# A change to a kernel

A Trainium2 kernel in raw Bass. Each change is traced through the code before it is run; then its result is given, and at the end why.

## The inputs

From the reference program:

~~~python
kernel_name = 'mk_seq_preln_d1_jaxref_r8_b5dda9'
_drawn_inputs = setup_inputs
def setup_inputs(seed: int=0):
    np.random.seed(seed)
    _w = jnp.asarray
    def _L0_attn_setup():
        import jax, jax.numpy as jnp
        import numpy as np
        B, S, D = (2, 256, 256)
        H = 16
        HD = D // H
        key = jax.random.key(seed)
        k1, k2, k3, k4, k5 = jax.random.split(key, 5)
        x = jax.random.normal(k1, (B, S, D), dtype=jnp.bfloat16)
        W_qkv = (jax.random.normal(k2, (D, 3 * D), dtype=jnp.float32) * (1.0 / np.sqrt(D))).astype(jnp.bfloat16)
        b_qkv = (jax.random.normal(k3, (3 * D,), dtype=jnp.float32) * 0.02).astype(jnp.bfloat16)
        W_out = (jax.random.normal(k4, (D, D), dtype=jnp.float32) * (1.0 / np.sqrt(D))).astype(jnp.bfloat16)
        b_out = (jax.random.normal(k5, (D,), dtype=jnp.float32) * 0.02).astype(jnp.bfloat16)
        return {'x': x, 'W_qkv': W_qkv, 'b_qkv': b_qkv, 'W_out': W_out, 'b_out': b_out}
    _L0_attn_in = _L0_attn_setup()
    def _L0_ffn_setup():
        import jax, jax.numpy as jnp
        import numpy as np
        DIM = 256
        HID = 704
        ZERO_POINT = 128.0
        def _qlinear(x, wq, scale):
            W = (wq.astype(jnp.float32) - ZERO_POINT) * scale[:, None]
            return jnp.einsum('bsd,hd->bsh', x, W)
        key = jax.random.key(seed)
        ks = jax.random.split(key, 7)
        B, S = (4, 256)
        sg = jax.random.uniform(ks[1], (HID,)) * (0.02 / np.sqrt(DIM)) + 0.0001
        su = jax.random.uniform(ks[3], (HID,)) * (0.02 / np.sqrt(DIM)) + 0.0001
        sd = jax.random.uniform(ks[5], (DIM,)) * (0.02 / np.sqrt(HID)) + 0.0001
        return {'x': jax.random.normal(ks[0], (B, S, DIM), dtype=jnp.float32), 'wq_gate': jax.random.randint(ks[2], (HID, DIM), 0, 32, dtype=jnp.int32), 's_gate': sg, 'wq_up': jax.random.randint(ks[4], (HID, DIM), 0, 32, dtype=jnp.int32), 's_up': su, 'wq_down': jax.random.randint(ks[6], (DIM, HID), 0, 32, dtype=jnp.int32), 's_down': sd}
    _L0_ffn_in = _L0_ffn_setup()
    _d = {'L0_attn_x': _L0_attn_in['x'], 'L0_attn_W_qkv': _L0_attn_in['W_qkv'], 'L0_attn_b_qkv': _L0_attn_in['b_qkv'], 'L0_attn_W_out': _L0_attn_in['W_out'], 'L0_attn_b_out': _L0_attn_in['b_out'], 'L0_ffn_wq_gate': _L0_ffn_in['wq_gate'], 'L0_ffn_s_gate': _L0_ffn_in['s_gate'], 'L0_ffn_wq_up': _L0_ffn_in['wq_up'], 'L0_ffn_s_up': _L0_ffn_in['s_up'], 'L0_ffn_wq_down': _L0_ffn_in['wq_down'], 'L0_ffn_s_down': _L0_ffn_in['s_down']}
    _x0 = _d['L0_attn_x']
    _d['L0_attn_x'] = jax.random.normal(jax.random.fold_in(jax.random.key(seed), 1), (4, 512, 256), dtype=_x0.dtype)
    del _x0
    return _d
def setup_inputs(seed=0):
    import zlib
    import numpy as np
    out = dict(_drawn_inputs(seed))
    spreads = {}
    factors = {'L0_attn_b_out': 2.936, 'L0_ffn_s_gate': 8.0, 'L0_ffn_s_up': 8.0, 'L0_ffn_s_down': 8.0}
    for name, (base, spread) in spreads.items():
        noise = np.random.default_rng([zlib.crc32(name.encode()), seed]).standard_normal(out[name].shape)
        drawn = base * np.exp(spread * noise) if base else spread * noise
        out[name] = jnp.asarray(drawn.astype(out[name].dtype))
    for name, factor in factors.items():
        out[name] = (out[name] * factor).astype(out[name].dtype)
    return out
~~~

## The kernel

This version passes the check below.

~~~python
import concourse.bass as bass
from concourse import mybir
from contextlib import ExitStack
def preln_attention_ffn(nc, x, w_qkv, b_qk, b_v, w_out, b_out, wq_gate, wq_up, wq_down, s_gate, s_gate_rest,
                        s_up, s_up_rest, s_down, out):
    f32, bf16, i32 = mybir.dt.float32, mybir.dt.bfloat16, mybir.dt.int32
    ALU, ACT, AX = mybir.AluOpType, mybir.ActivationFunctionType, mybir.AxisListType
    B, S, D = x.shape
    H = 16
    HD = D // H
    HID = wq_gate.shape[1]
    P = 128
    KT = D // P
    QT = S // P
    GH = 4
    G = H // GH
    U = G * QT
    HT = (HID + P - 1) // P
    HP = [min(P, HID - P * i) for i in range(HT)]
    ZERO_POINT = 128.0
    EPS = 1e-5
    SCALE = float(HD) ** -0.5
    MASKED = -1.0e30
    FOLD = 16
    PARTS = 3
    HALVES = [[(0, 4, 4)], [(0, 4, 2)], [(0, 2, 1), (2, 2, 1)], [(0, 2, 1), (2, 2, 1)]]
    FIRST_HALF = [0, 1, 2, 4]
    NGH = 6
    NH = G * NGH
    RING = 2
    AHEAD = 2 * QT
    COLS = [GH * P * (qt + 1) for qt in range(QT)]
    COL0 = [sum(COLS[:qt]) for qt in range(QT)]
    XQ = 4
    QK = (("K0", 1, 0, 2, D), ("Q0", 0, 0, 0, 0), ("K1", 1, 1, 3, D + P), ("Q1", 0, 1, 1, P))
    PJ = 1 + len(QK) + 2
    MIX_USES = ["OT", "W0", "W1", "FT"]
    KEY_LOADS = 16 * GH
    FFN_LOADS = 16 * 9
    ATTN_LOADS = 16 * 4
    LAG_MAX = 1
    LAG_EXP = 2
    LAG_SUM = 4
    LAG_SCALE = 5
    LAG_TRANSPOSE = 5
    LAG_PV = 7
    LAG = 8
    START = 12
    AT = {"OT": 11, "W0": 12, "W1": 12, "norm2": 13, "FT": 13, "silu0": 4, "silu1": 10, "y0": 12, "y1": 15,
          "whole": 0, "hi": 1, "mid": 4, "lo": 8, "down": 9}
    OWN_GATE_AT = {14: (0,), 15: (1,)}
    OWN_GATES = sum(len(steps) for steps in OWN_GATE_AT.values())
    GATE_AT = {0: (2,), 1: (3,), 2: (4,), 3: (5,), 4: (6,), 5: (7,), 6: (8,), 7: (9,), 8: (10,), 9: (11,)}
    DOWN_AT = {6: (0,), 7: (1,), 8: (2,), 9: (3,), 10: (4,), 11: (5,), 12: (6,), 13: (7,), 14: (8, 9), 15: (10, 11)}
    KEYS_AT = {0: (0,), 1: (1,), 3: (2,), 5: (3,)}
    SUBTRACT_BY_POOL = ((3,), (3,), (3,), (3,))
    DIVIDE_BY_POOL = ((), (), (), ())
    HALF = S // 2
    HQ = QT // 2
    TAIL_BANKS = 4
    def use(b, name):
        return len(MIX_USES) * b + MIX_USES.index(name)
    with ExitStack() as ctx:
        def sb(name, shape, dt):
            return ctx.enter_context(nc.sbuf_tensor(name, shape, dt))
        def pb(name, shape, dt):
            return ctx.enter_context(nc.psum_tensor(name, shape, dt))
        def sem(name):
            return ctx.enter_context(nc.semaphore(name))
        x_sb = sb("x_sb", [P, B * QT, D], bf16)
        xn = sb("xn", [P, B * QT, D], bf16)
        wqkv = sb("wqkv", [P, KT, 3 * D], bf16)
        wout = sb("wout", [P, KT, D], bf16)
        bias_qk = sb("bias_qk", [P, 4], bf16)
        bias_v = sb("bias_v", [P, D], bf16)
        bias_out = sb("bias_out", [P, D], bf16)
        sdown = sb("sdown", [P, D], f32)
        sgate = sb("sgate", [P, HT], f32)
        sup = sb("sup", [P, HT], f32)
        ident = sb("ident", [P, P], bf16)
        mask = sb("mask", [P, GH, P], bf16)
        half = sb("half", [P, QT], f32)
        stats = sb("stats", [P, QT, 6], f32)
        meanvar = sb("meanvar", [P, QT, 2], f32)
        mean_r = sb("mean_r", [P, QT], bf16)
        var_r = sb("var_r", [P, QT], bf16)
        veps = sb("veps", [P, QT], bf16)
        dev = sb("dev", [P, QT], bf16)
        rdev = sb("rdev", [P, QT], f32)
        centred = sb("centred", [P, QT, D], bf16)
        xnT = sb("xnT", [P, KT, S], bf16)
        x1T = sb("x1T", [P, KT, S], bf16)
        q_dense = sb("q_dense", [P, 2, B * S], bf16)
        k_dense = sb("k_dense", [P, 2, B * S], bf16)
        k_alone = sb("k_alone", [P, H, S], bf16)
        v_all = sb("v_all", [P, B * QT, D], bf16)
        probs = sb("probs", [P, 2, sum(COLS)], bf16)
        probsT = sb("probsT", [P, sum(COLS) // P, P], bf16)
        top = sb("top", [P, AHEAD, GH], bf16)
        total = sb("total", [P, AHEAD, GH], bf16)
        rtotal = sb("rtotal", [P, AHEAD, GH], f32)
        o_all = sb("o_all", [P, B * QT, D], bf16)
        oT = sb("oT", [P, KT, S], bf16)
        p_sb = sb("p_sb", [P, QT, D], bf16)
        wg_i = sb("wg_i", [P, KT, HID], i32)
        wu_i = sb("wu_i", [P, KT, HID], i32)
        wd_i = sb("wd_i", [P, HT, D], i32)
        wg = sb("wg", [P, PARTS, KT, HID], bf16)
        wu = sb("wu", [P, PARTS, KT, HID], bf16)
        wg_f = wg_i[:, :, :].bitcast(f32)
        wu_f = wu_i[:, :, :].bitcast(f32)
        wd = wd_i[:, :, :].bitcast(f32)
        gate = sb("gate", [P, 2, HT, HALF], f32)
        up = sb("up", [P, 2, HT, HALF], f32)
        y_out = sb("y_out", [P, B * QT, D], f32)
        ps_s = pb("ps_s", [P, RING, 2, S], f32)
        ps_o = pb("ps_o", [P, S], f32)
        ps_x = pb("ps_x", [P, S], f32)
        ps_g = pb("ps_g", [P, 2, HALF], f32)
        ps_y = pb("ps_y", [P, HQ, D], f32)
        ps_t = ps_x[:, :].bitcast(bf16)
        in_x0 = sem("in_x0")
        in_x = sem("in_x")
        in_w = sem("in_w")
        in_attn = sem("in_attn")
        in_ffn = sem("in_ffn")
        in_keys = [sem(f"in_keys{g}") for g in range(G)]
        blank = sem("blank")
        consts = sem("consts")
        zeroed = sem("zeroed")
        spare = sem("spare")
        ln_stat = sem("ln_stat")
        ln_var = sem("ln_var")
        ln_round = sem("ln_round")
        ln_eps = sem("ln_eps")
        ln_dev = sem("ln_dev")
        ln_recip = sem("ln_recip")
        ln_centred = sem("ln_centred")
        ln_done = sem("ln_done")
        proj_ready = sem("proj_ready")
        proj_read = sem("proj_read")
        x_ready = sem("x_ready")
        x_read = sem("x_read")
        v_ready = sem("v_ready")
        qk_ready = sem("qk_ready")
        scores_ready = sem("scores_ready")
        scores_out = sem("scores_out")
        top_done = sem("top_done")
        diff_ready = sem("diff_ready")
        pool_diff_ready = sem("pool_diff_ready")
        exp_done = sem("exp_done")
        total_done = sem("total_done")
        recip_done = sem("recip_done")
        probs_ready = sem("probs_ready")
        pool_probs_ready = sem("pool_probs_ready")
        in_probsT = [sem(f"in_probsT{i}") for i in range(XQ)]
        unit_done = sem("unit_done")
        o_out = sem("o_out")
        p_biased = sem("p_biased")
        x1_ready = sem("x1_ready")
        w_whole = sem("w_whole")
        w_rest = sem("w_rest")
        wd_whole = sem("wd_whole")
        gu_ready = sem("gu_ready")
        gu_read = sem("gu_read")
        silu_done = sem("silu_done")
        hid_ready = sem("hid_ready")
        y_ready = sem("y_ready")
        y_read = sem("y_read")
        y_done = sem("y_done")
        stored = sem("stored")
        passed = sem("passed")
        def wait(eng, sem, value):
            if not isinstance(value, int) or value > 0:
                eng.wait_ge(sem, value)
        def wait_apart(eng, sem, value):
            if not isinstance(value, int) or value > 0:
                eng.wait_ge(sem, value)
                eng.sem_inc(passed, 1)
        def in_turns(eng, turn, beside, before=lambda *_: None):
            def place(b, t):
                def at(back):
                    i = t - back
                    if isinstance(b, int) and ((b == 0 and i < 0) or (b == B - 1 and i >= U)):
                        return None
                    return b + i // U, i % U
                return at
            for t in range(START):
                turn(place(0, t))
            for w in range(U):
                before(0, w, False)
                turn(place(0, START + w))
                beside(0, w, False)
            with eng.Fori(1, B - 1) as b:
                for w in range(U):
                    before(b, w, True)
                    turn(place(b, START + w))
                    beside(b, w, True)
            for w in range(U):
                before(B - 1, w, True)
                turn(place(B - 1, START + w))
                beside(B - 1, w, True)
        def shared(b, u):
            per_batch = [bool(DIVIDE_BY_POOL[v % QT]) for v in range(U)]
            return sum(per_batch) * b + sum(per_batch[:u + 1])
        def unit_cols(u):
            qt = u % QT
            return probs[:, (u // QT) % 2, COL0[qt]:COL0[qt] + COLS[qt]]
        def unit_heads(u):
            return unit_cols(u).rearrange("p (h k) -> p h k", h=GH)
        def tile_of(buf, b, t):
            return buf[:, bass.ds(QT * b + t, 1), :].rearrange("p a d -> p (a d)")
        proj_banks = [ps_x[:, :]] + [ps_s[:, j // 2, j % 2, :] for j in range(len(QK))] + [
            ps_g[:, :, :].rearrange("p j s -> p (j s)"), ps_y[:, :, :].rearrange("p q d -> p (q d)")]
        def gate_up_bank(n, tail):
            m = (n - OWN_GATES + 1) % TAIL_BANKS if tail else 0
            if m == 0:
                return ps_g[:, :, :]
            return ps_s[:, (m - 1) // 2, (m - 1) % 2, :].rearrange("p (j s) -> p j s", j=2)
        block = ctx.enter_context(nc.Block())
        @block.sync
        def _(sp):
            def load_keys(b, g):
                t, r = divmod(g * GH * HD, P)
                wait_apart(sp, qk_ready, 4 * b + 2 * t + 1)
                for j in range(GH):
                    rows = slice(r + HD * j, r + HD * (j + 1))
                    sp.dma_start(k_alone[rows, GH * g + j, :],
                                 k_dense[rows, t, bass.ds(S * b, S)]).then_inc(in_keys[g], 16)
            def transpose_probs(b, u):
                qt = u % QT
                c = COL0[qt] // P
                wait_apart(sp, unit_done, U * b + u + 1 - XQ + AHEAD)
                wait_apart(sp, probs_ready, U * b + u + 1)
                if DIVIDE_BY_POOL[qt]:
                    wait_apart(sp, pool_probs_ready, shared(b, u))
                sp.dma_start_transpose(out=probsT[:, c:c + COLS[qt] // P, :],
                                       in_=unit_cols(u)).then_inc(in_probsT[u % XQ], 16)
            ov = out.rearrange("b (t p) d -> p b t d", p=P)
            def store(b, i):
                wait_apart(sp, y_done, 2 * b + i + 1)
                sp.dma_start(ov[:, bass.ds(b, 1), HQ * i:HQ * (i + 1), :].rearrange("p a t d -> p (a t) d"),
                             y_out[:, bass.ds(QT * b + HQ * i, HQ), :]).then_inc(stored, 16)
            def attention_turn(at):
                if at(LAG_TRANSPOSE):
                    transpose_probs(*at(LAG_TRANSPOSE))
            def beside(b, w, ffn):
                if not isinstance(b, int) or b < B - 1:
                    for g in KEYS_AT.get(w, ()):
                        wait_apart(sp, scores_ready, NH * b + NGH * (g + 1))
                        load_keys(b + 1, g)
                for i in range(2):
                    if ffn and w == min(AT[f"y{i}"] + 1, U - 1):
                        store(b - 1, i)
            xv = x.rearrange("b (t p) d -> p (b t) d", p=P)
            sp.dma_start(x_sb[:, 0:QT, :], xv[:, 0:QT, :]).then_inc(in_x0, 16)
            sp.dma_start(wqkv[:, :, :], w_qkv.rearrange("(k p) n -> p k n", p=P)).then_inc(in_w, 16)
            sp.dma_start(x_sb[:, QT:B * QT, :], xv[:, QT:B * QT, :]).then_inc(in_x, 16)
            sp.dma_start(wout[:, :, :], w_out.rearrange("(k p) n -> p k n", p=P)).then_inc(in_attn, 16)
            for dst, src in ((wg_i, wq_gate), (wu_i, wq_up)):
                sp.dma_start(dst[:, :, :], src.rearrange("(k p) h -> p k h", p=P)).then_inc(in_ffn, 16)
            sp.dma_start(wd_i[:, 0:HT - 1, :],
                         wq_down[0:P * (HT - 1), :].rearrange("(t p) d -> p t d", p=P)).then_inc(in_ffn, 16)
            sp.dma_start(wd_i[0:HP[-1], HT - 1, :], wq_down[P * (HT - 1):HID, :]).then_inc(in_ffn, 16)
            sp.wait_ge(zeroed, 1)
            for g in range(G):
                load_keys(0, g)
            in_turns(sp, attention_turn, beside)
            store(B - 1, 0)
            store(B - 1, 1)
            sp.wait_ge(stored, 16 * 2 * B)
        @block.gpsimd
        def _(pool):
            def deviation(k):
                pool.wait_ge(ln_eps, k + 1)
                pool.tensor_tensor(dev[:, :], veps[:, :], half[:, :], ALU.pow).then_inc(ln_dev, 1)
            def bias_values(b):
                pool.wait_ge(proj_read, PJ * (b + 2))
                v = v_all[:, bass.ds(QT * b, QT), :]
                pool.tensor_tensor(v, v, bias_v[:, :].unsqueeze(1).to_broadcast([P, QT, D]),
                                   ALU.add).then_inc(v_ready, 1)
            def hidden(b, i):
                pool.wait_ge(silu_done, 2 * b + i + 1)
                pool.tensor_tensor(gate[:, i, :, :], gate[:, i, :, :], up[:, i, :, :], ALU.mult).then_inc(hid_ready, 1)
            def add_residual(b, i):
                y = y_out[:, bass.ds(QT * b + HQ * i, HQ), :]
                pool.wait_ge(y_read, 2 * b + i + 2)
                pool.tensor_tensor(y, y, x_sb[:, bass.ds(QT * b + HQ * i, HQ), :], ALU.add).then_inc(y_done, 1)
            def rests(part):
                for j, (rest, w) in enumerate(((wg_f, wg), (wu_f, wu))):
                    pool.wait_ge(w_whole, 2 * (part + 1) + j + 1)
                    pool.tensor_tensor(rest, rest, w[:, part, :, :], ALU.subtract).then_inc(w_rest, 1)
            def subtract_max(b, u):
                wait_apart(pool, top_done, U * b + u + 1)
                for h in SUBTRACT_BY_POOL[u % QT]:
                    v = unit_heads(u)[:, h, :]
                    done = pool.tensor_scalar(v, v, top[:, u % AHEAD, h:h + 1], None, ALU.subtract)
                done.then_inc(pool_diff_ready, 1)
            def divide_by_sum(b, u):
                wait_apart(pool, recip_done, U * b + u + 1)
                for h in DIVIDE_BY_POOL[u % QT]:
                    v = unit_heads(u)[:, h, :]
                    done = pool.tensor_scalar(v, v, rtotal[:, u % AHEAD, h:h + 1], None, ALU.mult)
                done.then_inc(pool_probs_ready, 1)
            def attention_turn(at):
                if at(LAG_MAX):
                    subtract_max(*at(LAG_MAX))
                if at(LAG_SCALE) and DIVIDE_BY_POOL[at(LAG_SCALE)[1] % QT]:
                    divide_by_sum(*at(LAG_SCALE))
            def before(b, w, ffn):
                if w == AT["norm2"]:
                    deviation(b + B)
            def beside(b, w, ffn):
                for part, name in enumerate(("hi", "mid")):
                    if not ffn and w == AT[name] + 1:
                        rests(part)
                for i in range(2):
                    if ffn and w == AT[f"silu{i}"]:
                        hidden(b - 1, i)
                    if ffn and w == AT[f"y{i}"]:
                        add_residual(b - 1, i)
            pool.memset(half[:, :], 0.5).then_inc(blank, 1)
            pool.memset(ident[:, :], 0.0).then_inc(blank, 1)
            pool.memset(mask[:, :, :], 0.0).then_inc(blank, 1)
            pool.wait_ge(blank, 3)
            pool.affine_select(out=ident[:, :], in_=ident[:, :], compare_op=ALU.not_equal, fill=1.0, base=0,
                               pattern=[[-1, P]], channel_multiplier=1).then_inc(consts, 1)
            pool.affine_select(out=mask[:, :, :], in_=mask[:, :, :], compare_op=ALU.is_ge, fill=MASKED, base=0,
                               pattern=[[0, GH], [-1, P]], channel_multiplier=1).then_inc(consts, 1)
            pool.memset(k_alone[:, :, :].rearrange("p h s -> p (h s)").bitcast(f32), 0.0).then_inc(zeroed, 1)
            deviation(0)
            pool.wait_ge(in_attn, ATTN_LOADS)
            with pool.Fori(0, B - 1) as b:
                deviation(b + 1)
                bias_values(b)
            bias_values(B - 1)
            in_turns(pool, attention_turn, beside, before)
            for i in range(2):
                add_residual(B - 1, i)
        @block.scalar
        def _(act):
            def blocks_out(value, dst):
                act.wait_ge(x_ready, value + 1)
                nc.scalar.copy(dst[:, :, :].rearrange("p k s -> p (k s)"), ps_t).then_inc(x_read, 1)
            def projections_out(b):
                act.wait_ge(proj_ready, PJ * b + 1)
                nc.scalar.copy(xnT[:, :, :].rearrange("p k s -> p (k s)"), ps_t).then_inc(proj_read, 1)
                for j, (_, key, t, _, _) in enumerate(QK, 1):
                    act.wait_ge(proj_ready, PJ * b + j + 1)
                    nc.scalar.copy((q_dense, k_dense)[key][:, t, bass.ds(S * b, S)], proj_banks[j]).then_inc(proj_read, 1)
                for i in range(2):
                    j = 1 + len(QK) + i
                    act.wait_ge(proj_ready, PJ * b + j + 1)
                    nc.scalar.copy(v_all[:, bass.ds(QT * b + 2 * i, 2), :],
                                   proj_banks[j].rearrange("p (t d) -> p t d", t=2)).then_inc(proj_read, 1)
            def projection_out(b, i):
                if i == 0:
                    act.wait_ge(x1_ready, b + 1)
                act.wait_ge(x_ready, use(b, f"W{i}") + 1)
                nc.scalar.copy(p_sb[:, 2 * i:2 * i + 2, :],
                               ps_x[:, :].rearrange("p (t d) -> p t d", t=2)).then_inc(x_read, 1)
            def scores_to_sbuf(b, u):
                qt = u % QT
                w = P * (qt + 1)
                act.wait_ge(unit_done, U * b + u + 1)
                for i, (h0, nh, per_bank) in enumerate(HALVES[qt]):
                    k = FIRST_HALF[qt] + i
                    act.wait_ge(scores_ready, NH * b + NGH * (u // QT) + k + 1)
                    src = ps_s[:, k % RING, 0:nh // per_bank, 0:per_bank * w]
                    dst = unit_cols(u)[:, w * h0:w * (h0 + nh)].rearrange("p (a k) -> p a k", a=nh // per_bank)
                    nc.scalar.copy(dst, src).then_inc(scores_out, 1)
            def exponentials(b, u):
                act.wait_ge(diff_ready, U * b + u + 1)
                act.wait_ge(pool_diff_ready, U * b + u + 1)
                nc.scalar.activation(unit_cols(u), unit_cols(u), ACT.Exp, scale=SCALE).then_inc(exp_done, 1)
            def gate_up_out(b, n, tail):
                i, t = divmod(n, HT)
                h = HP[t]
                bank = gate_up_bank(n, tail)
                if t == 0:
                    act.wait_ge(y_ready, 2 * b + i + 1)
                act.wait_ge(gu_ready, 2 * HT * b + n + 1)
                nc.scalar.activation(gate[0:h, i, t, :], bank[0:h, 0, :], ACT.Copy, scale=sgate[0:h, t:t + 1])
                nc.scalar.activation(up[0:h, i, t, :], bank[0:h, 1, :], ACT.Copy,
                                     scale=sup[0:h, t:t + 1]).then_inc(gu_read, 1)
            def silu(b, i):
                act.wait_ge(gu_read, 2 * HT * b + HT * (i + 1) + 1)
                nc.scalar.activation(gate[:, i, :, :], gate[:, i, :, :], ACT.Silu).then_inc(silu_done, 1)
            def whole_weights(w):
                for j, (src, whole, dst) in enumerate(((wg_i, wg_f, wg), (wu_i, wu_f, wu))):
                    if w == AT["whole"]:
                        nc.scalar.activation(whole, src[:, :, :], ACT.Copy, bias=-ZERO_POINT).then_inc(w_whole, 1)
                    for part, name in enumerate(("hi", "mid", "lo")):
                        if w == AT[name]:
                            if part == 0:
                                act.wait_ge(w_whole, j + 1)
                            else:
                                act.wait_ge(w_rest, 2 * (part - 1) + j + 1)
                            nc.scalar.copy(dst[:, part, :, :], whole).then_inc(w_whole, 1)
                if w == AT["down"]:
                    nc.scalar.activation(wd[:, 0:HT - 1, :], wd_i[:, 0:HT - 1, :], ACT.Copy,
                                         bias=-ZERO_POINT).then_inc(wd_whole, 1)
                    nc.scalar.activation(wd[0:HP[-1], HT - 1, :], wd_i[0:HP[-1], HT - 1, :], ACT.Copy,
                                         bias=-ZERO_POINT).then_inc(wd_whole, 1)
            def attention_turn(at):
                if at(0):
                    scores_to_sbuf(*at(0))
                if at(LAG_EXP):
                    exponentials(*at(LAG_EXP))
            def beside(b, w, ffn):
                if not ffn:
                    whole_weights(w)
                if w == AT["OT"]:
                    blocks_out(use(b, "OT"), oT)
                for i in range(2):
                    if w == AT[f"W{i}"]:
                        projection_out(b, i)
                    if ffn and w == AT[f"silu{i}"]:
                        silu(b - 1, i)
                if w == AT["FT"]:
                    blocks_out(use(b, "FT"), x1T)
            def before(b, w, ffn):
                for n in OWN_GATE_AT.get(w, ()):
                    gate_up_out(b, n, False)
                for n in GATE_AT.get(w, ()) if ffn else ():
                    gate_up_out(b - 1, n, False)
            act.dma_start(bias_qk[:, :], b_qk).then_inc(in_attn, 16)
            act.dma_start(bias_v[:, :], b_v.partition_broadcast(P)).then_inc(in_attn, 16)
            act.dma_start(bias_out[:, :], b_out.partition_broadcast(P)).then_inc(in_attn, 16)
            act.dma_start(sdown[:, :], s_down.partition_broadcast(P)).then_inc(in_ffn, 16)
            for dst, src, rest in ((sgate, s_gate, s_gate_rest), (sup, s_up, s_up_rest)):
                act.dma_start(dst[:, 0:HT - 1], src).then_inc(in_ffn, 16)
                act.dma_start(dst[0:HP[-1], HT - 1:HT], rest).then_inc(in_ffn, 16)
            act.sem_inc(scores_out, RING)
            act.sem_inc(gu_read, 1)
            act.sem_inc(proj_read, PJ)
            act.sem_inc(x_read, 1)
            with act.Fori(0, B) as b:
                projections_out(b)
            act.wait_ge(in_ffn, FFN_LOADS)
            act.wait_ge(spare, 2)
            in_turns(act, attention_turn, beside, before)
            for n in range(OWN_GATES, 2 * HT):
                gate_up_out(B - 1, n, True)
                if n % HT == HT - 1:
                    silu(B - 1, n // HT)
        @block.vector
        def _(dve):
            def layernorm(k, b, fold=1):
                wait_apart(dve, ln_done, QT * k)
                for t in range(QT):
                    nc.vector.bn_stats(stats[:, t, :], tile_of(x_sb, b, t)).then_inc(ln_stat, 1)
                wait_apart(dve, ln_stat, QT * (k + 1))
                for t in range(QT):
                    nc.vector.bn_aggr(meanvar[:, t, :], stats[:, t, :]).then_inc(ln_var, 1)
                dve.wait_ge(ln_var, QT * (k + 1))
                nc.vector.tensor_copy(var_r[:, :], meanvar[:, :, 1]).then_inc(ln_round, 1)
                nc.vector.tensor_copy(mean_r[:, :], meanvar[:, :, 0]).then_inc(ln_round, 1)
                dve.wait_ge(ln_round, 2 * (k + 1))
                nc.vector.tensor_scalar(veps[:, :], var_r[:, :], EPS, None, ALU.add).then_inc(ln_eps, 1)
                for t in range(QT):
                    nc.vector.tensor_scalar(centred[:, t, :], tile_of(x_sb, b, t), mean_r[:, t:t + 1], None,
                                            ALU.subtract).then_inc(ln_centred, 1)
                dve.wait_ge(ln_dev, k + 1)
                nc.vector.reciprocal(rdev[:, :], dev[:, :]).then_inc(ln_recip, 1)
                wait_apart(dve, ln_centred, QT * (k + 1))
                dve.wait_ge(ln_recip, k + 1)
                for t in range(QT):
                    nc.vector.tensor_scalar(tile_of(xn, b, t).rearrange("p (r a) -> p r a", r=fold),
                                            centred[:, t, :].rearrange("p (a r) -> p r a", r=fold),
                                            rdev[:, t:t + 1], None, ALU.mult).then_inc(ln_done, 1)
            def bias_queries_keys(b):
                for j, (_, key, t, col, _) in enumerate(QK, 1):
                    v = (q_dense, k_dense)[key][:, t, bass.ds(S * b, S)]
                    dve.wait_ge(proj_read, PJ * (b + 1) + j + 1)
                    nc.vector.tensor_scalar(v, v, bias_qk[:, col:col + 1], None, ALU.add).then_inc(qk_ready, 1)
            def find_max(b, u):
                k = FIRST_HALF[u % QT] + len(HALVES[u % QT])
                dve.wait_ge(scores_out, RING + NH * b + NGH * (u // QT) + k)
                for h in range(GH):
                    v = unit_heads(u)[:, h, :]
                    done = nc.vector.tensor_scalar(v, v, 1.0, MASKED, ALU.mult, ALU.max,
                                                   accum_out=top[:, u % AHEAD, h:h + 1])
                done.then_inc(top_done, 1)
            def subtract_max(b, u):
                dve.wait_ge(top_done, U * b + u + 1)
                for h in range(GH):
                    if h in SUBTRACT_BY_POOL[u % QT]:
                        continue
                    v = unit_heads(u)[:, h, :]
                    done = nc.vector.tensor_scalar(v, v, top[:, u % AHEAD, h:h + 1], None, ALU.subtract)
                done.then_inc(diff_ready, 1)
            def sum_exponentials(b, u):
                dve.wait_ge(exp_done, U * b + u + 1)
                for h in range(GH):
                    v = unit_heads(u)[:, h, :]
                    done = nc.vector.tensor_scalar(v, v, 1.0, 0.0, ALU.mult, ALU.add,
                                                   accum_out=total[:, u % AHEAD, h:h + 1])
                done.then_inc(total_done, 1)
            def invert_sum(b, u):
                dve.wait_ge(total_done, U * b + u + 1)
                nc.vector.reciprocal(rtotal[:, u % AHEAD, :], total[:, u % AHEAD, :]).then_inc(recip_done, 1)
            def divide_by_sum(b, u):
                dve.wait_ge(recip_done, U * b + u + 1)
                for h in range(GH):
                    if h in DIVIDE_BY_POOL[u % QT]:
                        continue
                    v = unit_heads(u)[:, h, :]
                    done = nc.vector.tensor_scalar(v, v, rtotal[:, u % AHEAD, h:h + 1], None, ALU.mult)
                done.then_inc(probs_ready, 1)
            def heads_out(b, u):
                g = u // QT
                w = GH * HD
                dve.wait_ge(unit_done, U * b + u + 1 + AHEAD)
                nc.vector.tensor_copy(o_all[:, bass.ds(QT * b, QT), w * g:w * (g + 1)],
                                      ps_o[:, 0:QT * w].rearrange("p (t c) -> p t c", t=QT)).then_inc(o_out, 1)
            def attention_turn(at):
                if at(LAG) and at(LAG)[1] % QT == QT - 1:
                    heads_out(*at(LAG))
                if at(LAG_SUM):
                    sum_exponentials(*at(LAG_SUM))
                if at(LAG_MAX):
                    find_max(*at(LAG_MAX))
                if at(LAG_SUM):
                    invert_sum(*at(LAG_SUM))
                if at(LAG_MAX):
                    subtract_max(*at(LAG_MAX))
                if at(LAG_SUM):
                    divide_by_sum(*at(LAG_SUM))
            def residual(b):
                dve.wait_ge(x_read, use(b, "W1") + 2)
                nc.vector.tensor_tensor(p_sb[:, :, :], p_sb[:, :, :],
                                        bias_out[:, :].unsqueeze(1).to_broadcast([P, QT, D]), ALU.add).then_inc(p_biased, 1)
                v = x_sb[:, bass.ds(QT * b, QT), :]
                dve.wait_ge(p_biased, b + 1)
                nc.vector.tensor_tensor(v, v, p_sb[:, :, :], ALU.add).then_inc(x1_ready, 1)
            def second_norm(k, b):
                wait_apart(dve, x1_ready, b + 2)
                layernorm(k, b)
            def finish_half(b, i):
                y = y_out[:, bass.ds(QT * b + HQ * i, HQ), :]
                dve.wait_ge(y_ready, 2 * b + i + 3)
                nc.vector.tensor_tensor(y, ps_y[:, :, :], sdown[:, :].unsqueeze(1).to_broadcast([P, HQ, D]),
                                        ALU.mult).then_inc(y_read, 1)
            def beside(b, w, ffn):
                for i in range(2):
                    if ffn and w == AT[f"y{i}"]:
                        finish_half(b - 1, i)
            def before(b, w, ffn):
                if w == AT["norm2"]:
                    residual(b)
                    second_norm(b + B, b)
            nc.vector.memset(gate[HP[-1]:P, :, HT - 1, :], 0.0).then_inc(spare, 1)
            nc.vector.memset(up[HP[-1]:P, :, HT - 1, :], 0.0).then_inc(spare, 1)
            dve.sem_inc(o_out, 1)
            dve.sem_inc(x1_ready, 1)
            dve.sem_inc(y_read, 1)
            dve.wait_ge(in_x0, 16)
            layernorm(0, 0, FOLD)
            dve.wait_ge(in_attn, ATTN_LOADS)
            dve.wait_ge(in_x, 16)
            with dve.Fori(0, B - 1) as b:
                layernorm(b + 1, b + 1, FOLD)
                bias_queries_keys(b)
            bias_queries_keys(B - 1)
            dve.wait_ge(in_ffn, FFN_LOADS)
            in_turns(dve, attention_turn, beside, before)
            for i in range(2):
                dve.wait_ge(silu_done, 2 * B - 1 + i)
                nc.vector.tensor_tensor(gate[:, i, :, :], gate[:, i, :, :], up[:, i, :, :], ALU.mult).then_inc(hid_ready, 1)
            finish_half(B - 1, 0)
            finish_half(B - 1, 1)
        @block.tensor
        def _(pe):
            def transpose_blocks(src, b):
                for k in range(KT):
                    for t in range(QT):
                        done = nc.tensor.transpose(ps_t[:, S * k + P * t:S * k + P * (t + 1)],
                                                   tile_of(src, b, t)[:, P * k:P * k + P], ident[:, :])
                return done
            def rows_times(bank, lhsT, rhs, i):
                for a in range(2):
                    t = 2 * i + a
                    for k in range(KT):
                        done = nc.tensor.matmul(bank[:, D * a:D * a + D], lhsT[:, k, P * t:P * t + P], rhs(k),
                                                start=(k == 0), stop=(k == KT - 1))
                return done
            def project(b):
                pe.wait_ge(ln_done, QT * (b + 1))
                pe.wait_ge(proj_read, PJ * b + 1)
                transpose_blocks(xn, b).then_inc(proj_ready, 1)
                pe.wait_ge(proj_read, PJ * (b + 1) + 1)
                for j, (*_, col) in enumerate(QK, 1):
                    for k in range(KT):
                        done = nc.tensor.matmul(proj_banks[j], wqkv[:, k, col:col + P], xnT[:, k, :],
                                                start=(k == 0), stop=(k == KT - 1))
                    done.then_inc(proj_ready, 1)
                for i in range(2):
                    rows_times(proj_banks[1 + len(QK) + i], xnT, lambda k: wqkv[:, k, 2 * D:3 * D],
                               i).then_inc(proj_ready, 1)
            def scores(b, u):
                g, qt = divmod(u, QT)
                w = P * (qt + 1)
                if qt == 0 and g % 2 == 0:
                    pe.wait_ge(qk_ready, 4 * b + g + 2)
                if qt == 0:
                    pe.wait_ge(in_keys[g], KEY_LOADS * (b + 1))
                for i, (h0, nh, per_bank) in enumerate(HALVES[qt]):
                    k = FIRST_HALF[qt] + i
                    pe.wait_ge(scores_out, NH * b + NGH * g + k + 1)
                    if qt == 0:
                        nc.tensor.matmul(ps_s[:, k % RING, 0, :], ident[:, :],
                                         mask[:, :, :].rearrange("p h k -> p (h k)"), start=True, stop=False)
                    for j in range(nh):
                        a, c = divmod(j, per_bank)
                        bank = ps_s[:, k % RING, a, :]
                        h = GH * g + h0 + j
                        done = nc.tensor.matmul(bank[:, w * c:w * (c + 1)],
                                                q_dense[:, h // 8, bass.ds(S * b + P * qt, P)], k_alone[:, h, 0:w],
                                                start=(qt > 0), stop=(qt == 0 and j == nh - 1))
                        if qt > 0:
                            done = nc.tensor.matmul(bank[:, w * (c + 1) - P:w * (c + 1)], ident[:, :], mask[:, 0, :],
                                                    start=False, stop=True)
                    done.then_inc(scores_ready, 1)
            def head_products(b, u):
                g, qt = divmod(u, QT)
                if u == 0:
                    pe.wait_ge(v_ready, b + 1)
                pe.wait_ge(in_probsT[u % XQ], 16 * (U // XQ * b + u // XQ + 1))
                if qt == 0:
                    pe.wait_ge(o_out, G * b + g + 1)
                for h in range(GH):
                    c = GH * HD * qt + HD * h
                    for kb in range(qt + 1):
                        block = COL0[qt] // P + (qt + 1) * h + kb
                        v = tile_of(v_all, b, kb)
                        f = HD * (GH * g + h)
                        done = nc.tensor.matmul(ps_o[:, c:c + HD], probsT[:, block, :], v[:, f:f + HD],
                                                start=(kb == 0), stop=(kb == qt))
                done.then_inc(unit_done, 1)
            def gate_up(b, n, tail):
                i, t = divmod(n, HT)
                h = HP[t]
                bank = gate_up_bank(n, tail)
                if n == 0:
                    pe.wait_ge(w_whole, 8)
                    pe.wait_ge(x_read, use(b, "FT") + 2)
                pe.wait_ge(gu_read, 2 * HT * b + n + 1 - (TAIL_BANKS - 1 if tail else 0))
                for j, w in enumerate((wg, wu)):
                    for m in range(PARTS * KT):
                        done = nc.tensor.matmul(bank[0:h, j, :], w[:, m // KT, m % KT, P * t:P * t + h],
                                                x1T[:, m % KT, HALF * i:HALF * (i + 1)], start=(m == 0),
                                                stop=(m == PARTS * KT - 1))
                done.then_inc(gu_ready, 1)
            def down(b, i, tiles):
                pe.wait_ge(hid_ready, 2 * b + i + 1)
                pe.wait_ge(wd_whole, 2)
                pe.wait_ge(y_read, 2 * b + i + 1)
                for t in tiles:
                    h = HP[t]
                    for q in range(HQ):
                        done = nc.tensor.matmul(ps_y[:, q, :], gate[0:h, i, t, P * q:P * q + P], wd[0:h, t, :],
                                                start=(t == 0 and q == 0), stop=(t == HT - 1), skip_group_check=True)
                if HT - 1 in tiles:
                    done.then_inc(y_ready, 1)
            def project_out(b, name):
                if name == "OT":
                    pe.wait_ge(o_out, G * (b + 1) + 1)
                    pe.wait_ge(x_read, use(b, name) + 1)
                    transpose_blocks(o_all, b).then_inc(x_ready, 1)
                else:
                    pe.wait_ge(x_read, use(b, name) + 1)
                    rows_times(ps_x[:, :], oT, lambda k: wout[:, k, :], int(name[1])).then_inc(x_ready, 1)
            def ffn_input(b):
                pe.wait_ge(ln_done, QT * (B + b + 1))
                pe.wait_ge(x_read, use(b, "FT") + 1)
                transpose_blocks(xn, b).then_inc(x_ready, 1)
            def attention_turn(at):
                if at(0):
                    scores(*at(0))
                if at(LAG_PV):
                    head_products(*at(LAG_PV))
            def beside(b, w, ffn):
                for name in ("OT", "W0", "W1"):
                    if w == AT[name]:
                        project_out(b, name)
                if w == AT["FT"]:
                    ffn_input(b)
                if ffn:
                    for n in DOWN_AT.get(w, ()):
                        down(b - 1, n // HT, (n % HT,))
            def before(b, w, ffn):
                for n in OWN_GATE_AT.get(w, ()):
                    gate_up(b, n, False)
                for n in GATE_AT.get(w, ()) if ffn else ():
                    gate_up(b - 1, n, False)
            pe.sem_inc(unit_done, AHEAD)
            pe.sem_inc(y_ready, 2)
            pe.wait_ge(consts, 2)
            pe.wait_ge(in_w, 16)
            with pe.Fori(0, B) as b:
                project(b)
            pe.wait_ge(proj_read, PJ * (B + 1))
            pe.wait_ge(in_attn, ATTN_LOADS)
            in_turns(pe, attention_turn, beside, before)
            pe.wait_ge(scores_out, NH * B + RING)
            for n in range(OWN_GATES, 2 * HT):
                gate_up(B - 1, n, True)
            down(B - 1, 0, range(HT))
            down(B - 1, 1, range(HT))
_INS = ["x", "w_qkv", "b_qk", "b_v", "w_out", "b_out", "wq_gate", "wq_up", "wq_down", "s_gate", "s_gate_rest",
        "s_up", "s_up_rest", "s_down"]
def kernel(**inputs):
    import numpy as _np
    import concourse.bacc as _bacc
    from concourse import mybir as _mybir
    from concourse.bass_utils import run_bass_kernel_spmd as _run
    P, FOLD = 128, 16
    given = {name: _np.asarray(a) for name, a in inputs.items()}
    D = given["L0_attn_x"].shape[-1]
    HID = given["L0_ffn_s_gate"].shape[0]
    full = HID // P * P
    b_qkv = given["L0_attn_b_qkv"]
    laid = {
        "x": given["L0_attn_x"],
        "w_qkv": given["L0_attn_W_qkv"].reshape(D // FOLD, FOLD, -1).transpose(1, 0, 2).reshape(D, -1),
        "b_qk": b_qkv[:2 * D].reshape(-1, P).T,
        "b_v": b_qkv[2 * D:],
        "w_out": given["L0_attn_W_out"],
        "b_out": given["L0_attn_b_out"],
        "wq_gate": given["L0_ffn_wq_gate"].T,
        "wq_up": given["L0_ffn_wq_up"].T,
        "wq_down": given["L0_ffn_wq_down"].T,
        "s_gate": given["L0_ffn_s_gate"][:full].reshape(-1, P).T,
        "s_gate_rest": given["L0_ffn_s_gate"][full:].reshape(-1, 1),
        "s_up": given["L0_ffn_s_up"][:full].reshape(-1, P).T,
        "s_up_rest": given["L0_ffn_s_up"][full:].reshape(-1, 1),
        "s_down": given["L0_ffn_s_down"],
    }
    nc = _bacc.Bacc("TRN2", target_bir_lowering=False, num_devices=1)
    arrays, args = {}, []
    for name in _INS:
        a = _np.ascontiguousarray(laid[name])
        arrays[f"in_{name}"] = a
        args.append(nc.dram_tensor(f"in_{name}", a.shape, _mybir.dt.from_np(a.dtype), kind="ExternalInput").ap())
    args.append(nc.dram_tensor("out", given["L0_attn_x"].shape, _mybir.dt.float32, kind="ExternalOutput").ap())
    preln_attention_ffn(nc, *args)
    r = _run(nc, [arrays], core_ids=[0])
    return r.results[0]["out"]
~~~

## The check

Each version is built for the chip and then run in the instruction-level simulator with its race detector on. The run must end, and the outputs must be finite and agree with the reference within bounds. A version can fail by a data race, a semaphore race, a deadlock, NaN or inf, wrong values, a read of memory that it has not written, or a refusal by the build. The simulator fills memory that was never written with NaN and refuses most reads of bytes that still belong to an earlier tile.

## Change 1, to the kernel above

~~~diff
--- before.py
+++ after.py
@@ -34,6 +34,7 @@
     XQ = 4
     QK = (("K0", 1, 0, 2, D), ("Q0", 0, 0, 0, 0), ("K1", 1, 1, 3, D + P), ("Q1", 0, 1, 1, P))
     PJ = 1 + len(QK) + 2
+    WARMING_PRODUCTS, IDLE_PRODUCTS, NORM_PRODUCTS = 10, 3, 0
     MIX_USES = ["OT", "W0", "W1", "FT"]
     KEY_LOADS = 16 * GH
     FFN_LOADS = 16 * 9
@@ -168,6 +169,7 @@
         y_ready = sem("y_ready")
         y_read = sem("y_read")
         y_done = sem("y_done")
+        last_y_done = sem("last_y_done")
         stored = sem("stored")
         passed = sem("passed")
         def wait(eng, sem, value):
@@ -238,7 +240,10 @@
                                        in_=unit_cols(u)).then_inc(in_probsT[u % XQ], 16)
             ov = out.rearrange("b (t p) d -> p b t d", p=P)
             def store(b, i):
-                wait_apart(sp, y_done, 2 * b + i + 1)
+                if isinstance(b, int) and b == B - 1:
+                    sp.wait_ge(last_y_done, i + 1)
+                else:
+                    wait_apart(sp, y_done, 2 * b + i + 1)
                 sp.dma_start(ov[:, bass.ds(b, 1), HQ * i:HQ * (i + 1), :].rearrange("p a t d -> p (a t) d"),
                              y_out[:, bass.ds(QT * b + HQ * i, HQ), :]).then_inc(stored, 16)
             def attention_turn(at):
@@ -335,8 +340,6 @@
                 bias_values(b)
             bias_values(B - 1)
             in_turns(pool, attention_turn, beside, before)
-            for i in range(2):
-                add_residual(B - 1, i)
         @block.scalar
         def _(act):
             def blocks_out(value, dst):
@@ -568,8 +571,12 @@
             for i in range(2):
                 dve.wait_ge(silu_done, 2 * B - 1 + i)
                 nc.vector.tensor_tensor(gate[:, i, :, :], gate[:, i, :, :], up[:, i, :, :], ALU.mult).then_inc(hid_ready, 1)
-            finish_half(B - 1, 0)
-            finish_half(B - 1, 1)
+            for i in range(2):
+                finish_half(B - 1, i)
+                y = y_out[:, QT * (B - 1) + HQ * i:QT * (B - 1) + HQ * (i + 1), :]
+                dve.wait_ge(y_read, 2 * B + i)
+                nc.vector.tensor_tensor(y, y, x_sb[:, QT * (B - 1) + HQ * i:QT * (B - 1) + HQ * (i + 1), :],
+                                        ALU.add).then_inc(last_y_done, 1)
         @block.tensor
         def _(pe):
             def transpose_blocks(src, b):
@@ -585,10 +592,15 @@
                         done = nc.tensor.matmul(bank[:, D * a:D * a + D], lhsT[:, k, P * t:P * t + P], rhs(k),
                                                 start=(k == 0), stop=(k == KT - 1))
                 return done
+            def keep_warm(bank, products):
+                for _ in range(products):
+                    nc.tensor.matmul(bank, ident[:, :], mask[:, :, :].rearrange("p h k -> p (h k)"),
+                                     start=True, stop=True)
             def project(b):
                 pe.wait_ge(ln_done, QT * (b + 1))
                 pe.wait_ge(proj_read, PJ * b + 1)
                 transpose_blocks(xn, b).then_inc(proj_ready, 1)
+                keep_warm(ps_o[:, :], IDLE_PRODUCTS)
                 pe.wait_ge(proj_read, PJ * (b + 1) + 1)
                 for j, (*_, col) in enumerate(QK, 1):
                     for k in range(KT):
@@ -672,8 +684,9 @@
                     pe.wait_ge(x_read, use(b, name) + 1)
                     rows_times(ps_x[:, :], oT, lambda k: wout[:, k, :], int(name[1])).then_inc(x_ready, 1)
             def ffn_input(b):
+                pe.wait_ge(x_read, use(b, "FT") + 1)
+                keep_warm(ps_x[:, :], NORM_PRODUCTS)
                 pe.wait_ge(ln_done, QT * (B + b + 1))
-                pe.wait_ge(x_read, use(b, "FT") + 1)
                 transpose_blocks(xn, b).then_inc(x_ready, 1)
             def attention_turn(at):
                 if at(0):
@@ -697,6 +710,7 @@
             pe.sem_inc(unit_done, AHEAD)
             pe.sem_inc(y_ready, 2)
             pe.wait_ge(consts, 2)
+            keep_warm(ps_o[:, :], WARMING_PRODUCTS)
             pe.wait_ge(in_w, 16)
             with pe.Fori(0, B) as b:
                 project(b)
~~~

### Trace

**Step 1. The hunks in order.**
- Constants: `WARMING_PRODUCTS, IDLE_PRODUCTS, NORM_PRODUCTS = 10, 3, 0`.
- A new semaphore `last_y_done`.
- `store`: for the integer b == B-1 it waits on `last_y_done` at i+1, otherwise on `y_done` as before.
- Pool: the tail `add_residual(B - 1, i)` is removed.
- Vector tail: each `finish_half(B - 1, i)` is followed by a wait on `y_read` and an add of `x_sb` into `y_out`, incrementing `last_y_done`.
- Tensor: `keep_warm` is defined; `project` calls it on `ps_o` with 3 products.
- `ffn_input`: its two waits change places, with `keep_warm(ps_x, 0)` between them.
- Tensor prologue: ten products into `ps_o` between the `consts` and `in_w` waits.

Sizes: B = 4, S = 512, D = 256, QT = 4, HQ = 2, U = 16.

**Step 2. Which branch does each store take?** In `beside`, `store(b - 1, i)` runs when `ffn` is true. In the Fori, b is a loop value, so `isinstance(b, int)` is false and the `y_done` branch is taken. In the last static pass b = 3, so `store(2, i)` gets an integer 2, which is not B-1 = 3; it also waits on `y_done`, at 5 and 6. Only the trailing `store(B - 1, 0)` and `store(B - 1, 1)` take the new branch, with targets 1 and 2.

Remaining increments of `y_done`: Pool's `add_residual(b - 1, i)` for b = 1, 2, 3 and i = 0, 1, six in all. The largest remaining wait is 2·2+1+1 = 6, so it is met. Nothing else waits on `y_done`. The final `sp.wait_ge(stored, 16 * 2 * B)` needs 128; eight stores still give 8·16 = 128.

**Step 3. Did Pool's removed tail carry anything else?** It waited for `y_read` at 2·3+i+2, that is 8 and 9, read `x_sb`, and incremented `y_done`. No engine counted on those two increments except the last stores, which now look elsewhere. Pool's stream simply ends after `in_turns`, whose last turn does not depend on the removed work.

**Step 4. Can the Vector tail hang on its own semaphore?** `y_read` starts at 1 from `dve.sem_inc(y_read, 1)`. `finish_half` for batches 0 to 2 adds six, giving 7.
- i = 0: `finish_half(3, 0)` waits `y_ready` at 2·3+0+3 = 9. Tensor starts that semaphore at 2 and six halves make 8; `down(3, 0)` makes 9. The multiply brings `y_read` to 8, and the new wait `2 * B + i` is 8.
- i = 1: `y_ready` must be 10, which comes from `down(3, 1)`. That `down` waits `y_read` at 2·3+1+1 = 8, already met. The multiply brings it to 9, and the new wait is 9.

Each target equals the total including the newest multiply, so neither can be passed early. Every increment of `y_read` is from Vector, so there is one source. The Tensor wait for 8 does not require the residual add, so there is no cycle.

**Step 5. Is the read after write on Vector ordered?** The add reads `y` written by the multiply just before it. The Trainium skill's VectorE page warns that the drain does not make a same-engine read-after-write safe without a semaphore. Here `dve.wait_ge(y_read, 2 * B + i)` waits for the multiply's own completion increment, which closes it.

The other input, `x_sb` of batch 3, is last written by `residual(3)` with `x1_ready`; `second_norm` waits `x1_ready` at b+2 = 5, and the initial 1 plus four residuals is 5. Vector has thus already waited on that write.

**Step 6. Are the operands legal and the values the same?** Both inputs are in SBUF and start at partition 0, so the two-quadrant hazard does not arise. `y` is f32 `[128, 2, 256]`, `x_sb` is bf16 of the same shape, and the output is f32. Vector computes in fp32, so Pool's former sum is preserved. The slices are 12:14 and 14:16, matching `QT * b + HQ * i` for b = 3.

**Step 7. Does the last DMA read finished bytes?** `last_y_done` is incremented by the add, not by the multiply. Store 0 needs 1, given only by the first add's completion; store 1 needs 2. While store 0 reads tiles 12 and 13, Vector writes tiles 14 and 15, which are disjoint. Vector is one strict FIFO, so the count cannot come out of order. The plain `sp.wait_ge` in place of `wait_apart` still stands before the DMA on the same queue; the `passed` increment it leaves out has no waiter.

**Step 8. What do the warming products read?** `ident` and `mask`, both bf16. `pe.wait_ge(consts, 2)` precedes the first one, and both `affine_select` calls must finish to make 2, so neither operand is unwritten. K = 128, M = 128, N = 4·128 = 512 fp32 columns, exactly one bank. Contents are 0 or -1e30, and identity times that is finite. No dependence on `wqkv`, so standing before `in_w` is harmless.

**Step 9. Does `ps_o` have another user at that time?** PSUM is full with eight banks: four in `ps_s`, then `ps_o`, `ps_x`, `ps_g`, `ps_y`. `proj_banks` names `ps_x`, the four `ps_s` banks, `ps_g` and `ps_y`, not `ps_o`. Scalar's `projections_out` therefore never touches it. The only reader is `heads_out`, which waits `unit_done` at U·b+u+1+AHEAD. The initial `pe.sem_inc(unit_done, AHEAD)` gives 8, and u = 3 needs 12, so the four real head products come first. All warming products precede those in Tensor's program, and matmuls complete in program order. No bank conflict follows.

**Step 10. Could stale warming data or bits enter the sums?** In `head_products` each group begins with `start=(kb == 0)`, which overwrites its 16 columns and clears bits in the bank. Groups run one after another, and four units cover columns 0 to 255, all that `heads_out` reads. The -1e30 values are therefore replaced wherever they would be read. Warming groups are themselves closed with `start=True, stop=True`.

**Step 11. Does the insert in `project` disturb its counts?** The transposes' last instruction carries `proj_ready` before `keep_warm` is called, and the products carry no increment. The following wait at `PJ * (b + 1) + 1` needs Scalar's copy of `ps_t`, which does not need the products. `proj_ready` remains seven per batch.

**Step 12. The swapped waits in `ffn_input`.** With `NORM_PRODUCTS` at 0 nothing is issued between them, so `ps_x` gets no new writer. Both must still be met before `transpose_blocks(xn, b)`. The `x_read` target comes from Scalar's copy of W1; `ln_done` comes from Vector after `residual`, which waits on the same copy. Neither needs this Tensor instruction, so either order ends.

**Step 13. Weighing.** No fault was found on any path. The riskiest new access is the in-place residual add on Vector straight after the multiply that writes the same tile; `dve.wait_ge(y_read, 2 * B + i)` closes it with an exact count. Next is the use of `ps_o` for throwaway products, closed by `proj_banks` leaving that bank out and by `start=(kb == 0)`. The forecast is that the check passes.

Verdict before the run: it passes the check (chance of passing: 95 in 100).

### Result

The version passed the check.

## Why change 1 passed

A near version failed with a semaphore race:

~~~text
SemaphoreRace: DVE (I-3168) increments semaphore 154:y_done from 6 to 7 and is not ordered after SP (I-604)'s wait for it >= 6, which can be met by Pool (I-908) (incremented it to 6) and also by this update: on hardware the wait may pass after either.
~~~

From that version to this one:

~~~diff
--- before.py
+++ after.py
@@ -170,4 +170,5 @@
         y_read = sem("y_read")
         y_done = sem("y_done")
+        last_y_done = sem("last_y_done")
         stored = sem("stored")
         passed = sem("passed")
@@ -240,5 +241,8 @@
             ov = out.rearrange("b (t p) d -> p b t d", p=P)
             def store(b, i):
-                wait_apart(sp, y_done, 2 * b + i + 1)
+                if isinstance(b, int) and b == B - 1:
+                    sp.wait_ge(last_y_done, i + 1)
+                else:
+                    wait_apart(sp, y_done, 2 * b + i + 1)
                 sp.dma_start(ov[:, bass.ds(b, 1), HQ * i:HQ * (i + 1), :].rearrange("p a t d -> p (a t) d"),
                              y_out[:, bass.ds(QT * b + HQ * i, HQ), :]).then_inc(stored, 16)
@@ -573,5 +577,5 @@
                 dve.wait_ge(y_read, 2 * B + i)
                 nc.vector.tensor_tensor(y, y, x_sb[:, QT * (B - 1) + HQ * i:QT * (B - 1) + HQ * (i + 1), :],
-                                        ALU.add).then_inc(y_done, 1)
+                                        ALU.add).then_inc(last_y_done, 1)
         @block.tensor
         def _(pe):
~~~

The place most easily broken is the handover of batch 3's residual add from Pool to Vector, because the stores of batches 0 to 2 still count Pool's increments of `y_done`.

In the near version Vector's add ended in `.then_inc(y_done, 1)`. Pool makes six increments there, and `store(2, 1)` waits for 2·2+1+1 = 6. The message names that pattern: DVE raises `y_done` from 6 to 7, while SP's wait for 6 can be met by Pool's increment "and also by this update". I-604 is likely that store's wait.

The code shows no order between the two: Vector's new add waits `y_read` at 8, whereas Pool's `add_residual(2, 1)` waits at 7, and nothing on Vector's path waits for Pool's add. On hardware the sixth count could come from Vector, letting the store read `y_out` before Pool's add (not run).

Here Vector increments `last_y_done`, and `store` waits `sp.wait_ge(last_y_done, i + 1)` only for the integer `b == B - 1`. Pool alone feeds `y_done`, Vector alone feeds `last_y_done`. In the original kernel Pool made all eight increments in sequence. The deciding rule, that a wait met by one engine's increment must not be meetable in its place by an unordered increment from another engine, comes from the message.

The trace in hindsight. The forecast was right. Step 2 decided it by sending only the last two stores to the new semaphore and counting six Pool increments against a largest `y_done` wait of 6; step 7 tied `last_y_done` to the add. The trace says outright that a semaphore has one source only for `y_read`, in step 4; for `y_done` step 2 lists Pool's increments without drawing that conclusion. It never asked what a shared `y_done` would do, and step 13 ranked the read after write on Vector as riskiest instead. The pass leaves no race reported on `y_out`, `ps_o` or the two store semaphores in the simulator.

To carry over. When part of a sequence of increments moves from one engine to another, check that no remaining wait on the old semaphore can be met by the new engine's unordered increment in place of one of the old engine's; a separate semaphore for the moved part removed that here.
